# A change to a kernel

A Trainium2 kernel in Tile for eight cores. Each change is traced through the code before it is run; then its result is given, and at the end why.

## The inputs

From the reference program:

~~~python
kernel_name = 'mk_vit_tower_cls_d1_tok_img512_r4_086c2f'
~~~

The reference program's inputs, by name, type and shape, before any split over the cores:

~~~text
x: bfloat16 [64, 2, 104, 104]
cls_tok: bfloat16 [1, 1, 128]
L0_tok_gamma: bfloat16 [10, 104, 104]
L0_tok_beta: bfloat16 [10, 104, 104]
L0_tok_W: bfloat16 [128, 10, 8, 8]
L0_tok_b: bfloat16 [128]
L0_attn_Wq: bfloat16 [128, 128]
L0_attn_Wk: bfloat16 [128, 128]
L0_attn_Wv: bfloat16 [128, 128]
L0_attn_memory0: bfloat16 [128, 128]
L0_ffn_W: bfloat16 [7, 160, 160]
L0_ffn_b: bfloat16 [7, 160]
~~~

## The kernel

This version passes the check below.

~~~python
from concourse import mybir
import concourse.bass as bass
import concourse.tile as tile
import numpy as np
import ml_dtypes
from concourse.replica_groups import logical_to_physical_core_id, CoreAddress, get_dma_mask_from_physical
BF = mybir.dt.bfloat16
F32 = mybir.dt.float32
AL = mybir.AluOpType
AF = mybir.ActivationFunctionType
G = [list(range(8))]
AX = mybir.AxisListType.X
CH = [(0, 4), (4, 7), (7, 11), (11, 13)]
HALF = [(0, 7), (7, 13)]
PIECES = [(0, 4), (4, 7), (7, 13)]
GO = [0, 3, 4, 1, 2]
NPIX = 10.0 * 104 * 104
def input_shard_spec():
    return {}
def _consts():
    bf = ml_dtypes.bfloat16
    ca = np.zeros((128, 288), dtype=bf)
    for p in range(128):
        ca[p, p] = 1
    for s in range(2):
        for b in range(64):
            ca[64 * s + b, 128 + 2 * b + s] = 1
    for g in range(5):
        for c in range(2):
            for s in range(2):
                ca[g * 4 + c * 2 + s, 256 + c * 10 + g * 2 + s] = 1
    cb = np.zeros((128, 976), dtype=bf)
    for q in range(4):
        for k in range(2):
            for s in range(2):
                cb[q * 4 + k * 2 + s, (2 * q + s) * 64:(2 * q + s) * 64 + 64] = 1
    for p in range(128):
        cb[p, 512 + p % 64] = 1
        cb[p, 512 + 64 + p % 64] = 1
    cen = np.eye(128) - 1.0 / 128
    cb[:, 640:768] = cen.astype(bf)
    for b in range(64):
        cb[b, 768 + b] = 1
    cb[:, 832] = 1.0 / 128
    for q in range(4):
        for s in range(2):
            cb[:, 836 + q * 4 + s] = -1
            cb[:, 852 + q * 4 + 2 + s] = 1
    for q in range(16):
        for sx in range(2):
            cb[0, 896 + q * 4 + 2 + sx] = 1
    for c in range(2):
        for i in range(8):
            for j in range(8):
                px = c * 64 + i * 8 + j
                h = 0 if i < 4 else 1
                cb[px, 960 + h] = 1
                if j < 4:
                    cb[px, 960 + 4 + 2 + h] = 1
                else:
                    cb[px, 960 + 8 + 2 + h] = 1
    ct = np.zeros((8, 128, 144), dtype=bf)
    gm = np.ones((8, 128, 5, 13, 2), dtype=bf)
    for r in range(8):
        sr = min(2 * r, 11)
        for s in range(2):
            row = sr + s
            ok = (r <= 5) or (r == 6 and s == 1)
            for half in range(2):
                w = 1.0 if (row == 0 and half == 0) or (row == 12 and half == 1) else 2.0
                ct[r, 64 * s:64 * s + 64, half] = (1 + 2 * w) if ok else 0
                ct[r, 64 * s:64 * s + 64, 2 + half] = -w if ok else 0
            ct[r, 64 * s:64 * s + 64, 4] = 0.0 if ok else 1e30
            for c in range(2):
                for i in range(8):
                    for j in range(8):
                        px = c * 64 + i * 8 + j
                        for g in range(1, 5):
                            down = g >= 3
                            right = g in (2, 4)
                            if down and row == 0 and i < 4:
                                gm[r, px, g, :, s] = 0
                            if (not down) and row == 12 and i >= 4:
                                gm[r, px, g, :, s] = 0
                            if (not right) and j < 4:
                                gm[r, px, g, 0, s] = 0
                            if right and j >= 4:
                                gm[r, px, g, 12, s] = 0
    ct[:, :, 6:136] = gm.reshape(8, 128, 130)
    for r in range(8):
        ct[r, :, 136:136 + r] = 1
    return ca, cb, ct
def kernel(tc, ins, outs):
    nc = tc.nc
    out = outs[0]
    V, S, P, T = nc.vector, nc.scalar, nc.gpsimd, nc.tensor
    ET = mybir.EngineType
    ca_np, cb_np, ct_np = _consts()
    cad = nc.inline_tensor(ca_np, name="cad")
    cbd = nc.inline_tensor(cb_np, name="cbd")
    ctd = nc.inline_tensor(ct_np, name="ctd")
    with tc.sbuf_pool(name="sbuf", bufs=1) as pool, tc.psum_pool(name="pa", bufs=3) as ppa, tc.psum_pool(name="pb", bufs=3) as ppb, tc.psum_pool(name="pm", bufs=2) as pm:
        def sb(shape, dt, name):
            return pool.tile(shape, dt, name=name)
        def A(shape, dt, name):
            return ppa.tile(shape, dt, name=name, tag="a")
        def B(shape, dt, name):
            return ppb.tile(shape, dt, name=name, tag="b")
        def M(shape, dt, name):
            return pm.tile(shape, dt, name=name, tag="m")
        x = ins["x"][:, :, :, :].rearrange("b c i j -> b c (i j)")
        gb_in = [ins[n][:, :, :].rearrange("g i j -> g (i j)") for n in ("L0_tok_gamma", "L0_tok_beta")]
        xs = [sb([128, 8 + 1664 + 8], BF, f"xs{c}") for c in range(2)]
        xm = [t[:, 8:8 + 1664] for t in xs]
        wz = sb([128, 512], BF, "wz")
        gmr = [sb([20, 832], BF, f"gmr{k}") for k in range(2)]
        ca = sb([128, 288], BF, "ca")
        cb = sb([128, 976], BF, "cb")
        ct = sb([128, 144], BF, "ct")
        mi = sb([128, 7, 128], BF, "mi")
        W = sb([128, 640], BF, "W")
        W3 = sb([128, 4, 128], BF, "W3")
        brow = sb([1, 128], BF, "brow")
        ccol = sb([128, 1], BF, "ccol")
        crow = sb([64, 128], BF, "crow")
        wsq = sb([1, 2], F32, "wsq")
        sta = sb([128, 8, 2], F32, "sta")
        Sall = sb([128, 8, 128], BF, "Sall")
        oa = sb([128, 8, 13, 128], BF, "oa")
        o = sb([128, 13, 128], BF, "o")
        GX = {ET.PE, ET.Activation, ET.DVE, ET.Pool, ET.SP}
        def img(c, off, n):
            v = x[:, c, 0:n]
            return bass.AP(v.tensor, v.offset + off, [list(v.ap[0]), [1, n]])
        ncol = len(PIECES)
        with tc.collective(replica_groups=G, shared_outs=[sta[:], Sall[:], oa[:]], sems=2 + 2 * ncol) as cc, tc.manual_schedule(engines=GX):
            sems = cc.sems
            V.memset(xs[0][0:64, 0:424], 0.0)
            V.memset(xs[0][64:128, 0:8], 0.0)
            V.memset(xs[1][64:128, 1256:1680], 0.0)
            V.memset(xs[1][0:64, 1672:1680], 0.0)
            V.memset(xs[1][:, 0:8], 0.0)
            V.memset(xs[0][:, 1672:1680], 0.0)
            V.memset(wz[:], 0.0)
            for arm in tc.SwitchCoreId([ET.SP, ET.Activation], n=128):
                r = arm.logical % 8
                r0 = min(2 * r, 11) * 832
                D = nc.sync.dma_start
                D(out=xm[0][64:128], in_=img(0, r0 + 416, 1664))
                S.dma_start(out=gmr[0][:], in_=gb_in[0][:, r0:r0 + 1664].rearrange("g (s f) -> g s f", s=2))
                if r == 0:
                    D(out=xm[0][0:64, 416:1664], in_=img(0, r0, 1248))
                else:
                    D(out=xm[0][0:64], in_=img(0, r0 - 416, 1664))
                D(out=xm[1][0:64], in_=img(1, r0 - 416, 1664))
                n1 = 1248 if r >= 6 else 1664
                D(out=xm[1][64:128, 0:n1], in_=img(1, r0 + 416, n1))
                D(out=ct[:], in_=ctd[r])
                D(out=W[:], in_=ins["L0_tok_W"][:, :, :, :].rearrange("e c i j -> e (c i j)"))
                D(out=gmr[1][:], in_=gb_in[1][:, r0:r0 + 1664].rearrange("g (s f) -> g s f", s=2))
            P.dma_start(out=ca[:], in_=cad[:])
            nc.sync.dma_start(out=cb[:], in_=cbd[:])
            for i, n in enumerate(["L0_attn_Wq", "L0_attn_Wk", "L0_attn_Wv", "L0_attn_memory0"]):
                nc.sync.dma_start(out=W3[:, (0, 1, 3, 2)[i]], in_=ins[n][:, :])
            P.dma_start(out=crow[:], in_=ins["cls_tok"][0, :, :].broadcast_to([64, 128]))
            gt = sb([128, 5, 16, 2, 2], BF, "gt")
            V.memset(wsq[:], 1.0)
            eps7 = sb([128, 1], F32, "eps7")
            V.memset(eps7[:], 1e-7)
            V.memset(gt[:], 0.0)
            dum = M([128, 512], F32, "dum")
            def warm(n):
                for k in range(n):
                    T.matmul(dum[:], wz[:, 0:128], wz[:], start=True, stop=True)
            warm(7)
            S.activation(wsq[:, 1:2], wsq[:, 0:1], AF.Sqrt)
            ident = ca[:, 0:128]
            perm = ca[:, 128:256]
            selc = [ca[0:20, 256:266], ca[0:20, 266:276]]
            mk = cb[0:16, 0:512].rearrange("p (q b) -> p q b", b=64)
            cen = cb[:, 640:768]
            d64 = cb[:, 768:832]
            o128 = cb[:, 832:833]
            selk = [cb[:, 836:852], cb[:, 852:868]]
            krow = cb[0:1, 896:960]
            wcol = cb[:, 960:972].rearrange("p (k f) -> p k f", k=3)
            pf = sb([128, 8], F32, "pf")
            cf = sb([128, 128], F32, "cf")
            xp = sb([128, 13, 128], BF, "xp")
            xq = [sb([128, 14, 128], BF, f"xq{a}") for a in range(2)]
            def relay(eng, dst, w0, w1, row0, col0, c):
                n = w1 - w0
                base = 8 + row0 * 104 + col0 + 8 * w0
                src = xs[c][:, base:base + 7 * 104 + 8 * n]
                src = bass.AP(src.tensor, src.offset, [list(src.ap[0]), [8, n], [104, 8], [1, 8]])
                d = dst[:, w0:w1, 64 * c:64 * c + 64].rearrange("p w (i j) -> p w i j", i=8)
                (S.copy if eng is S else eng.tensor_copy)(d, src)
            gmx = [sb([20, 13, 64], BF, f"gmx{k}") for k in range(2)]
            def grelay(eng, k):
                eng.tensor_copy(gmx[k][:].rearrange("p w (i j) -> p w i j", j=8), gmr[k][:].rearrange("p (i w j) -> p w i j", i=8, w=13))
            gps = []
            def gtrans(k, gf=None):
                if gf is None:
                    gf = M([128, 160], F32, f"gps{k}")
                g = gf[:, 0:130].rearrange("p (j k) -> p j k", k=10)
                for j in range(13):
                    for c in range(2):
                        T.matmul(g[64 * c:64 * c + 64, j], gmx[k][:, j], selc[c], start=True, stop=True)
                gps.append((g, gf))
            gtm = sb([128, 5, 13, 2], BF, "gtm")
            def gview(k):
                return gps[k][0].rearrange("p j (g s) -> p g j s", s=2)
            st = sb([128, 2, 6], F32, "st")
            sqx = sb([128, 2, 128], BF, "sqx")
            (a0, b0), (a1, b1) = HALF
            grelay(P, 0)
            gtrans(0)
            warm(4)
            cls = sb([128, 64], BF, "cls")
            cst = sb([64, 8], F32, "cst")
            cj = sb([64, 128], F32, "cj")
            accs = sb([128, 2, 4], F32, "accs")
            junk = sb([128, 416], BF, "junk")
            junkv = sb([128, 416], BF, "junkv")
            def accum(k, h):
                S.activation(junk[:], xs[1][:, 424 + 416 * h:840 + 416 * h], (AF.Copy, AF.Square)[k], accum_out=accs[:, k, 2 + h:3 + h])
            for c in range(2):
                relay(V, xp, a0, b0, 4, 0, c)
                relay(V, xq[0], a0, b0 + 1, 0, -4, c)
                relay(V, xq[1], a0, b0 + 1, 8, -4, c)
                if c == 0:
                    relay(V, xp, a1, b1, 4, 0, c)
                    relay(P, xq[0], a1 + 1, b1 + 1, 0, -4, c)
                    relay(P, xq[1], a1 + 1, b1 + 1, 8, -4, c)
                    P.dma_start(out=brow[:], in_=ins["L0_tok_b"][:].unsqueeze(0))
                else:
                    relay(P, xp, a1, b1, 4, 0, c)
                    relay(P, xq[0], a1 + 1, b1 + 1, 0, -4, c)
                    relay(P, xq[1], a1 + 1, b1 + 1, 8, -4, c)
                if c == 1:
                    accum(1, 0)
                    accum(1, 1)
                    S.activation(sqx[:, 0:2], xp[:, 0:13:12], AF.Square)
                for h in range(2):
                    v = xs[c][:, 424 + 416 * h:840 + 416 * h]
                    i = 2 * c + h
                    if c == 0:
                        V.tensor_scalar(junkv[:], v, 1.0, 0.0, AL.mult, AL.add, accum_out=accs[:, 0, i:i + 1])
                    if c == 0:
                        S.activation(junk[:], v, AF.Square, accum_out=accs[:, 1, i:i + 1])
                if c == 0:
                    S.copy(gt[:, :, 0:13, 0, :], gview(0))
            V.tensor_tensor(gtm[:], gview(0), ct[:, 6:136].rearrange("p (g j s) -> p g j s", g=5, s=2), AL.mult)
            V.tensor_copy(pf[:], ct[:, 0:8])
            grelay(P, 1)
            P.dma_start(out=ccol[:], in_=ins["cls_tok"][0, :, :].rearrange("o e -> e o"), allow_slow_non_contiguous=True)
            gx = sb([128, 5, 13, 64, 2], BF, "gx")
            def trans(h, al, which, d):
                a, b = HALF[h]
                n = b - a
                if which == 0:
                    d[0] = al([128, n, 64, 2], BF, f"pe{h}")
                    for k in range(n):
                        T.matmul(d[0][:, k], xp[:, a + k], perm, is_transpose=True)
                else:
                    q = which - 1
                    d[which] = al([128, n + 1, 64, 2], BF, f"p{q}{h}")
                    for k in range(n + 1):
                        T.matmul(d[which][:, k], xq[q][:, a + k], perm, is_transpose=True)
            def srcs(h, d):
                n = HALF[h][1] - HALF[h][0]
                return [d[0][:, 0:n], d[2][:, 0:n], d[2][:, 1:n + 1], d[1][:, 0:n], d[1][:, 1:n + 1]]
            def gam(h, srcs, g):
                a, b = HALF[h]
                V.tensor_tensor(gx[:, g, a:b], srcs[g], gtm[:, g, a:b].unsqueeze(2).broadcast_to([128, b - a, 64, 2]), AL.mult)
            SS = sb([128, 2, 2, 128], BF, "SS")
            cv = [None] * 4
            def conv(c, al, gs):
                a, b = CH[c]
                if cv[c] is None:
                    cv[c] = al([128, b - a, 128], F32, f"cv{c}")
                for g in gs:
                    T.matmul(cv[c][:].rearrange("p j t -> p (j t)"), WT[:, g], gx[:, g, a:b].rearrange("p j b s -> p j s b"), start=(g == GO[0]), stop=False)
            d0, d1 = {}, {}
            WT = sb([128, 5, 128], BF, "WT")
            WX = sb([128, 2, 128], BF, "WX")
            MP = sb([128, 2, 128], BF, "MP")
            P0cT = MP[:, 1]
            MM = sb([128, 2, 128], BF, "MM")
            McT, Mc = MM[:, 0], MM[:, 1]
            WvT = sb([128, 128], BF, "WvT")
            Y = sb([128, 2, 128], BF, "Y")
            Y2 = sb([128, 128], BF, "Y2")
            GT = sb([128, 64], BF, "GT")
            GB = sb([16, 4, 128], BF, "GB")
            vcl = sb([1, 128], BF, "vcl")
            ucl = sb([128, 64], BF, "ucl")
            scl = sb([128, 128], BF, "scl")
            ocl = sb([64, 128], BF, "ocl")
            h2c = sb([64, 128], F32, "h2c")
            ch = sb([64, 4], F32, "ch")
            cjk = sb([64, 128], F32, "cjk")
            tot = sb([128, 2], F32, "tot")
            ms = sb([128, 10], F32, "ms")
            dg = sb([128, 2, 64], BF, "dg")
            srow = sb([16, 64], BF, "srow")
            St = sb([16, 8, 64], BF, "St")
            trans(0, A, 0, d0)
            wps = M([128, 5, 128], BF, "wps")
            for g in range(5):
                T.matmul(wps[:, g], W[:, 128 * g:128 * g + 128], ident, is_transpose=True)
            trans(0, A, 1, d0)
            trans(0, A, 2, d0)
            s0 = srcs(0, d0)
            S.copy(WT[:], wps[:])
            accum(0, 0)
            trans(1, B, 0, d1)
            tx = M([128, 2, 2, 128], F32, "tx")
            for q in range(2):
                T.matmul(tx[:, 0, q], xp[:, 12 * q], ident, start=True, stop=True)
            for q in range(2):
                T.matmul(tx[:, 1, q], sqx[:, q], ident, start=True, stop=True)
            S.copy(SS[:], tx[:])
            accum(0, 1)
            trans(1, B, 1, d1)
            for g in GO:
                gam(0, s0, g)
            conv(0, A, GO[0:3])
            gtile = M([128, 160], F32, "gps1")
            sf = gtile[:, 130:138].rearrange("p (k f) -> p k f", k=2)
            for k in range(2):
                for q in range(2):
                    T.matmul(sf[:, k], SS[:, k, q], wcol[:, q + 1], start=(q == 0), stop=(q == 1))
            tps = M([128, 2, 128], BF, "tps")
            T.matmul(tps[:, 0], W3[:, 2], ident, is_transpose=True)
            T.matmul(tps[:, 1], W3[:, 3], ident, is_transpose=True)
            S.copy(WX[:], tps[:])
            S.activation(cj[:], crow[:], AF.Copy, scale=1.0 / 128, accum_out=cst[:, 2:3])
            S.activation(cj[:], crow[:], AF.Square, accum_out=cst[:, 1:2])
            V.tensor_tensor(st[:, :, 4:6], sf[:, :, 2:4], pf[:, 2:4].unsqueeze(1).broadcast_to([128, 2, 2]), AL.mult)
            V.tensor_tensor(st[:, :, 0:4].rearrange("p k (c h) -> p k c h", c=2), accs[:].rearrange("p k (c h) -> p k c h", c=2), pf[:, 0:2].unsqueeze(1).unsqueeze(1).broadcast_to([128, 2, 2, 2]), AL.mult)
            sp = sb([128, 2], F32, "sp")
            V.tensor_reduce(sp[:], st[:], AX, AL.add)
            P.tensor_scalar(cf[:], cb[:, 512:640], 1.0 / NPIX, None, AL.mult)
            cc.remote_dma_broadcast_einops(sta[:], sp[:], remote_sem=sems[0], repeat="R p f -> S p R f")
            trans(1, B, 2, d1)
            gtrans(1, gtile)
            s1 = srcs(1, d1)
            S.copy(gt[:, :, 0:13, 1, :], gview(1))
            conv(1, A, GO[0:3])
            P.tensor_tensor(cst[:, 4:5], cst[:, 2:3], cst[:, 2:3], AL.mult)
            P.tensor_scalar(cst[:, 3:4], cst[:, 1:2], 1.0 / 128, 1e-5, AL.mult, AL.add)
            P.tensor_tensor(cst[:, 5:6], cst[:, 3:4], cst[:, 4:5], AL.subtract)
            for g in GO[0:3]:
                gam(1, s1, g)
            P.tensor_copy(cls[:], ccol[:].broadcast_to([128, 64]))
            GTp = M([128, 64], F32, "GTp")
            for g in range(5):
                T.matmul(GTp[:], WT[:, g], gt[:, g].rearrange("p j k s -> p (j k s)"), start=(g == 0), stop=False)
            T.matmul(GTp[:], brow[:], krow, start=False, stop=True)
            S.copy(GT[:], GTp[:])
            cc.wait_inc(sems[0], 16, acquire=[sta[:]])
            V.tensor_reduce(tot[:], sta[:].rearrange("p r k -> p k r"), AX, AL.add)
            gam(1, s1, GO[3])
            gam(1, s1, GO[4])
            sps = M([128, 512], F32, "sps")
            def fill(k):
                for _ in range(k):
                    T.matmul(sps[:, 320:512], wz[:, 0:128], wz[:, 0:192], start=True, stop=True)
            T.matmul(sps[:, 0:2], cf[:], tot[:], start=True, stop=True)
            S.copy(ms[:, 0:1], sps[:, 0:1])
            S.activation(ms[:, 8:9], sps[:, 0:1], AF.Square)
            S.activation(ms[:, 2:3], sps[:, 1:2], AF.Identity, bias=eps7[:])
            S.activation(ms[:, 1:2], ms[:, 8:9], AF.Sqrt, bias=ms[:, 2:3], scale=-1.0)
            P.tensor_scalar(dg[:, 0], d64, ms[:, 0:1], None, AL.mult)
            V.tensor_scalar(dg[:, 1], d64, ms[:, 1:2], None, AL.mult)
            conv(0, A, GO[3:5])
            GBp = M([16, 4, 128], BF, "GBp")
            for c, (a, b) in enumerate(CH):
                T.matmul(GBp[:, c], GT[:, 4 * a:4 * a + 16], ident, is_transpose=True)
            conv(1, A, GO[3:4])
            V.tensor_tensor(ms[:, 3:4], ms[:, 1:2], ms[:, 1:2], AL.mult)
            V.scalar_tensor_tensor(ms[:, 5:6], ms[:, 3:4], 1e-5, pf[:, 4:5], AL.mult, AL.add)
            for k in range(2):
                T.matmul(sps[0:16, 64:128], selk[k], dg[:, k], start=(k == 0), stop=(k == 1))
            S.copy(srow[:], sps[0:16, 64:128])
            conv(1, A, GO[4:5])
            S.copy(GB[:], GBp[:])
            conv(2, A, GO[0:3])
            V.tensor_tensor(St[:], mk, srow[:].unsqueeze(1).broadcast_to([16, 8, 64]), AL.mult)
            V.reciprocal(ms[:, 7:8], ms[:, 3:4])
            V.reciprocal(cst[:, 5:6], cst[:, 5:6])
            P.tensor_scalar(cst[:, 6:7], cst[:, 5:6], 64.0, None, AL.mult)
            epc = ms[:, 5:6]
            hX = sb([128, 13, 128], BF, "hX")
            Ux = sb([128, 13, 128], BF, "Ux")
            sq = sb([128, 13, 128], BF, "sq")
            ht = sb([128, 13, 128], BF, "ht")
            hz = sb([128, 13, 128], BF, "hz")
            vv = sb([128, 13, 128], BF, "vv")
            t1 = sb([128, 13], F32, "t1")
            t2 = sb([128, 13], F32, "t2")
            e2 = sb([128, 13], F32, "e2")
            vs = sb([128, 13], F32, "vs")
            rsd = sb([128, 13], F32, "rsd")
            zd = sb([128, 13], F32, "zd")
            St_b = sb([128, 128], BF, "St_b")
            T0b = sb([128, 128], BF, "T0b")
            def corr(c):
                n = CH[c][1] - CH[c][0]
                T.matmul(cv[c][:].rearrange("p j t -> p (j t)"), GB[:, c], St[:, 0:2 * n], start=False, stop=True)
            corr(0)
            corr(1)
            mps = M([128, 2, 128], F32, "mps")
            T.matmul(mps[:, 0], W3[:, 0], W3[:, 1], start=True, stop=True)
            T.matmul(mps[:, 1], W3[:, 0], WX[:, 0], start=True, stop=True)
            conv(2, A, GO[3:5])
            corr(2)
            stb = B([128, 512], F32, "stb")
            stp = stb[:, 0:26].rearrange("p (k j) -> p k j", k=2)
            vp = [None] * 4
            tp = [None] * 2
            def tok(c):
                a, b = CH[c]
                for j in range(a, b):
                    T.matmul(tp[c // 2][:, j - CH[c // 2 * 2][0]], hX[:, j], ident, is_transpose=True)
                for j in range(a, b):
                    T.matmul(vp[c][:, j - a], hX[:, j], WvT[:], start=True, stop=True)
            def stats(c):
                a, b = CH[c]
                for j in range(a, b):
                    T.matmul(sps[:, 448 + j:449 + j], hX[:, j], o128, start=True, stop=True)
                for j in range(a, b):
                    T.matmul(stp[:, 1, j:j + 1], sq[:, j], o128, start=True, stop=True)
            def chain(a, b):
                S.activation(t1[:, a:b], stp[:, 0, a:b], AF.Square)
                V.scalar_tensor_tensor(t2[:, a:b], stp[:, 1, a:b], epc, t1[:, a:b], AL.add, AL.subtract)
                V.reciprocal(vs[:, a:b], t2[:, a:b])
            def vsc(c):
                a, b = CH[c]
                V.tensor_tensor(vv[:, a:b], vp[c][:], vs[:, a:b].unsqueeze(2).broadcast_to([128, b - a, 128]), AL.mult)
            def hte(eng, c):
                a, b = CH[c]
                q0 = CH[c // 2 * 2][0]
                (S.copy if eng is S else V.tensor_copy)(ht[:, a:b], tp[c // 2][:, a - q0:b - q0])
            def tacc(c):
                a, b = CH[c]
                for j in range(a, b):
                    T.matmul(Tp[:, 0:128], ht[:, j], vv[:, j], start=(j == 0), stop=(j == 12))
            def uproj(c, al):
                a, b = CH[c]
                up = al([128, b - a, 128], F32, f"up{c}")
                T.matmul(up[:].rearrange("p j t -> p (j t)"), McT, hX[:, a:b].rearrange("p j t -> p (j t)"), start=True, stop=True)
                return up
            def hxe(eng, c):
                a, b = CH[c]
                (S.copy if eng is S else V.tensor_copy)(hX[:, a:b], cv[c][:])
            def sqe(eng, c):
                a, b = CH[c]
                if eng is S:
                    S.activation(sq[:, a:b], cv[c][:], AF.Square)
                else:
                    eng.tensor_tensor(sq[:, a:b], hX[:, a:b], hX[:, a:b], AL.mult)
            pos = [None] * 4
            offm = {}
            scal = [A, A, A]
            def scores(grps, eng):
                ncols = sum((CH[c][1] - CH[c][0] - jj) * 64 for c, jj in grps)
                nm = f"{grps[0][0]}_{grps[0][1]}"
                scp = A([128, ncols], F32, f"scp{nm}")
                scs = sb([128, ncols], BF, f"scs{nm}")
                off = 0
                for c, jj in grps:
                    a, b = CH[c]
                    n = b - a
                    w = (n - jj) * 64
                    for s in range(2):
                        T.matmul(scp[64 * s:64 * s + 64, off:off + w], hX[:, a + jj, 64 * s:64 * s + 64], Ux[:, a + jj:b, 64 * s:64 * s + 64], start=True, stop=True)
                    for q in range(jj, n):
                        offm[(c, jj, q)] = (scs, off + 64 * (q - jj))
                    off += w
                (S.copy if eng is S else V.tensor_copy)(scs[:], scp[:])
            def fbase(c):
                a, b = CH[c]
                for j in range(b - a):
                    for s in range(2):
                        rhs = D[:, c - 1, s] if c else T0b[:]
                        if c or s:
                            T.matmul(pos[c][64 * s:64 * s + 64, j], Ux[:, a + j, 64 * s:64 * s + 64], rhs, start=False, stop=False)
            def apply_(c):
                a, b = CH[c]
                for j in range(b - a):
                    for jj in range(j + 1):
                        scs, off = offm[(c, jj, j)]
                        for s in range(2):
                            T.matmul(pos[c][64 * s:64 * s + 64, j], scs[64 * s:64 * s + 64, off:off + 64], vv[64 * s:64 * s + 64, a + jj], start=False, stop=False)
            def resid(c, al):
                a, b = CH[c]
                pos[c] = al([128, b - a, 128], F32, f"po{c}")
                T.matmul(pos[c][:].rearrange("p j t -> p (j t)"), ident, hz[:, a:b].rearrange("p j t -> p (j t)"), start=True, stop=False)
            Pb = sb([128, 128], BF, "Pb")
            bn = sb([128, 13, 6], F32, "bn")
            f = sb([128, 8, 13], F32, "f")
            sm = sb([128, 13, 2], F32, "sm")
            def pfin(c):
                a, b = CH[c]
                for j in range(b - a):
                    T.matmul(pos[c][:, j], hX[:, a + j], Pb[:], start=False, stop=(j == b - a - 1))
            def bstat(c):
                a, b = CH[c]
                return [lambda j=j: V.bn_stats(bn[:, j], pos[c][:, j - a]) for j in range(a, b)]
            def small(a, b):
                q = slice(a, b)
                return [
                    lambda: V.tensor_tensor(f[:, 1, q], bn[:, q, 1], bn[:, q, 4], AL.subtract),
                    lambda: V.tensor_tensor(sm[:, q], bn[:, q, 1:3], bn[:, q, 4:6], AL.add),
                    lambda: V.scalar_tensor_tensor(f[:, 1, q], f[:, 1, q], 32.0, f[:, 1, q], AL.mult, AL.mult),
                    lambda: V.tensor_tensor(f[:, 3, q], sm[:, q, 1], e2[:, q], AL.add),
                    lambda: V.tensor_tensor(f[:, 3, q], f[:, 3, q], f[:, 1, q], AL.add),
                    lambda: V.reciprocal(f[:, 3, q], f[:, 3, q]),
                    lambda: S.activation(f[:, 4, q], f[:, 3, q], AF.Sqrt, scale=128.0)]
            def small2(a, b):
                q = slice(a, b)
                return [
                    lambda: V.scalar_tensor_tensor(f[:, 5, q], sm[:, q, 0], -0.5, f[:, 4, q], AL.mult, AL.mult),
                    lambda: V.tensor_tensor(f[:, 4, q], f[:, 4, q], rsd[:, q], AL.add)]
            def fin(c, engs):
                a, b = CH[c]
                for j in range(len(engs)):
                    if engs[j] is None:
                        continue
                    A_, B_ = f[:, 4, a + j:a + j + 1], f[:, 5, a + j:a + j + 1]
                    if engs[j] is S:
                        S.activation(o[:, a + j], pos[c][:, j], AF.Identity, bias=B_, scale=A_)
                    else:
                        V.tensor_scalar(o[:, a + j], pos[c][:, j], A_, B_, AL.mult, AL.add)
            def run(*ls):
                ls = [list(l) for l in ls]
                while any(ls):
                    for l in ls:
                        if l:
                            l.pop(0)()
            def chain0(a, b):
                V.tensor_copy(t1[:, a:b], stp[:, 0, a:b])
                V.scalar_tensor_tensor(t1[:, a:b], t1[:, a:b], -1.0, t1[:, a:b], AL.mult, AL.mult)
            def chain(a, b):
                V.scalar_tensor_tensor(t2[:, a:b], stp[:, 1, a:b], epc, t1[:, a:b], AL.add, AL.add)
                V.reciprocal(vs[:, a:b], t2[:, a:b])
            def means(c):
                for j in range(*CH[c]):
                    T.matmul(sps[:, 448 + j:449 + j], hX[:, j], o128, start=True, stop=True)
            def sqs(c):
                for j in range(*CH[c]):
                    T.matmul(stp[:, 1, j:j + 1], sq[:, j], o128, start=True, stop=True)
            def hzv(a, b):
                V.tensor_tensor(hz[:, a:b], ht[:, a:b], zd[:, a:b].unsqueeze(2).broadcast_to([128, b - a, 128]), AL.mult)
            hxe(S, 0)
            S.copy(Y[:], mps[:])
            hxe(S, 1)
            hxe(S, 2)
            sqe(V, 0)
            sqe(V, 1)
            sqe(V, 2)
            conv(3, B, GO)
            corr(3)
            mp2 = M([128, 3, 128], F32, "mp2")
            T.matmul(mp2[:, 0], Y[:, 0], cen, start=True, stop=True)
            T.matmul(mp2[:, 1], cen, Y[:, 1], start=True, stop=True)
            T.matmul(mp2[:, 2], cen, WX[:, 1], start=True, stop=True)
            for c in range(3):
                means(c)
            hxe(S, 3)
            S.activation(WvT[:], mp2[:, 2], AF.Copy, scale=0.01)
            S.copy(Y2[:], mp2[:, 0])
            for c in range(3):
                sqs(c)
            tp[0] = A([128, 7, 128], BF, "tpA")
            vp[0] = A([128, 4, 128], F32, "vp0")
            vp[1] = A([128, 3, 128], F32, "vp1")
            sqe(V, 3)
            for j in range(0, 7):
                T.matmul(tp[0][:, j], hX[:, j], ident, is_transpose=True)
            means(3)
            sqs(3)
            S.activation(t1[:], sps[:, 448:461], AF.Square)
            S.copy(P0cT, mp2[:, 1])
            V.scalar_tensor_tensor(t2[:], stp[:, 1], epc, t1[:], AL.add, AL.subtract)
            V.reciprocal(vs[:], t2[:])
            for j in range(0, 4):
                T.matmul(vp[0][:, j], hX[:, j], WvT[:], start=True, stop=True)
            vsc(0)
            mp3 = M([128, 2, 128], F32, "mp3")
            T.matmul(mp3[:, 0], Y2[:], cen, start=True, stop=True)
            T.matmul(mp3[:, 1], cen, Y2[:], start=True, stop=True)
            T.matmul(sps[0:1, 128:256], ccol[:], WvT[:], start=True, stop=True)
            S.copy(ht[:, 0:7], tp[0][:])
            S.copy(MM[:], mp3[:])
            P.tensor_tensor(mi[:], Mc.unsqueeze(1).broadcast_to([128, 7, 128]), ct[:, 136:143].unsqueeze(2).broadcast_to([128, 7, 128]), AL.mult)
            S.activation(vcl[:], sps[0:1, 128:256], AF.Copy, scale=cst[0:1, 6:7])
            for j in range(4, 7):
                T.matmul(vp[1][:, j - 4], hX[:, j], WvT[:], start=True, stop=True)
            vsc(1)
            tp[1] = B([128, 6, 128], BF, "tpB")
            vp[2] = B([128, 4, 128], F32, "vp2")
            vp[3] = stb[:, 256:512].rearrange("p (j e) -> p j e", j=2)
            for j in range(7, 13):
                T.matmul(tp[1][:, j - 7], hX[:, j], ident, is_transpose=True)
            T.matmul(sps[:, 256:320], McT, cls[:], start=True, stop=True)
            T.matmul(sps[:, 320:448], crow[0:1], vcl[:], start=True, stop=True)
            for j in range(7, 11):
                T.matmul(vp[2][:, j - 7], hX[:, j], WvT[:], start=True, stop=True)
            for j in range(11, 13):
                T.matmul(vp[3][:, j - 11], hX[:, j], WvT[:], start=True, stop=True)
            S.copy(ht[:, 7:13], tp[1][:])
            V.tensor_copy(scl[:], sps[:, 320:448])
            V.tensor_copy(ucl[:], sps[:, 256:320])
            vsc(2)
            for j in (11, 12):
                S.activation(vv[:, j], vp[3][:, j - 11], AF.Copy, scale=vs[:, j:j + 1])
            Tp = M([128, 512], F32, "Tp")
            def tfill(k):
                for _ in range(k):
                    T.matmul(Tp[:, 128:512], wz[:, 0:128], wz[:, 0:384], start=False, stop=False)
            D = sb([128, 4, 2, 128], BF, "D")
            def facc(s, c):
                for j in range(*CH[c]):
                    T.matmul(Fp[s][:, c], ht[64 * s:64 * s + 64, j], vv[64 * s:64 * s + 64, j], start=(j == CH[c][0]), stop=(j == CH[c][1] - 1), skip_group_check=True)
            tacc(0)
            up0 = uproj(0, A)
            V.tensor_copy(Ux[:, 0:4], up0[:])
            S.activation(zd[:], t2[:], AF.Sqrt, scale=ms[:, 7:8])
            for j in range(7, 13):
                P.tensor_scalar(hz[:, j], ht[:, j], zd[:, j:j + 1], None, AL.mult)
            tacc(1)
            Fp = [M([128, 4, 128], F32, "Fp0")]
            facc(0, 0)
            facc(0, 1)
            tacc(2)
            tacc(3)
            S.copy(St_b[:], Tp[:, 0:128])
            cc.remote_dma_broadcast_einops(Sall[:], St_b[:], remote_sem=sems[1], repeat="R p f -> S p R f")
            scores([(0, 0), (0, 1)], S)
            facc(0, 2)
            facc(0, 3)
            S.copy(D[:, :, 0], Fp[0][:])
            hzv(0, 4)
            scores([(0, 2), (0, 3)], V)
            V.tensor_tensor(D[:, 1, 0], D[:, 0, 0], D[:, 1, 0], AL.add)
            V.tensor_tensor(D[:, 2, 0], D[:, 1, 0], D[:, 2, 0], AL.add)
            V.tensor_tensor(T0b[:], D[:, 2, 0], D[:, 3, 0], AL.add)
            S.activation(cst[:, 7:8], cst[:, 5:6], AF.Sqrt)
            resid(0, B)
            up1 = uproj(1, A)
            S.copy(Ux[:, 4:7], up1[:])
            apply_(0)
            fbase(0)
            scores([(1, 0), (1, 1), (1, 2)], S)
            V.tensor_scalar(e2[:], t2[:], 1.28e-3, None, AL.mult)
            hzv(4, 7)
            pxp = M([128, 128], F32, "pxp")
            T.matmul(pxp[:], Mc, scl[:], start=True, stop=False)
            T.matmul(pxp[:], ident, P0cT, start=False, stop=False)
            cc.wait_inc(sems[1], 16, acquire=[Sall[:]])
            for k in range(7):
                T.matmul(pxp[:], mi[:, k], Sall[:, k], start=False, stop=(k == 6))
            S.copy(Pb[:], pxp[:])
            pfin(0)
            run(bstat(0))
            Fp.append(A([128, 3, 128], F32, "Fp1"))
            for c in range(3):
                facc(1, c)
            up2 = uproj(2, A)
            S.copy(D[:, 0:3, 1], Fp[1][:])
            S.copy(Ux[:, 7:11], up2[:])
            P.tensor_tensor(D[:, 0, 1], D[:, 0, 1], T0b[:], AL.add)
            P.tensor_tensor(D[:, 1, 1], D[:, 0, 1], D[:, 1, 1], AL.add)
            P.tensor_tensor(D[:, 2, 1], D[:, 1, 1], D[:, 2, 1], AL.add)
            S.activation(rsd[:], vs[:], AF.Sqrt)
            resid(1, B)
            apply_(1)
            run(small(0, 4))
            run(small2(0, 4))
            fin(0, [S, S, S, S])
            up3 = uproj(3, A)
            V.tensor_copy(Ux[:, 11:13], up3[:])
            fbase(1)
            pfin(1)
            scores([(2, 0), (2, 1)], V)
            run(bstat(1))
            scores([(2, 2), (2, 3), (3, 0), (3, 1)], V)
            cp2 = M([64, 128], F32, "cp2")
            T.matmul(cp2[:], cls[:], P0cT, start=True, stop=False)
            T.matmul(cp2[:], ucl[:], scl[:], start=False, stop=True)
            V.scalar_tensor_tensor(h2c[:], cp2[:], cst[:, 7:8], crow[:], AL.mult, AL.add)
            resid(2, B)
            fbase(2)
            apply_(2)
            pfin(2)
            run(small(4, 7))
            run(bstat(2))
            run(small2(4, 7))
            fin(1, [S, S, S])
            resid(3, A)
            fbase(3)
            apply_(3)
            pfin(3)
            run(bstat(3))
            run(small(7, 13))
            cb6 = sb([64, 6], F32, "cb6")
            V.bn_stats(cb6[:], h2c[:])
            V.bn_aggr(ch[:, 0:2], cb6[:])
            run(small2(7, 13))
            fin(2, [S, S, S, S])
            P.tensor_scalar(ch[:, 1:2], ch[:, 1:2], 1e-5, None, AL.add)
            V.reciprocal(ch[:, 1:2], ch[:, 1:2])
            fin(3, [V, V])
            S.activation(ch[:, 2:3], ch[:, 1:2], AF.Sqrt)
            outv = out[:, :, :]
            V.tensor_scalar(ch[:, 3:4], ch[:, 0:1], ch[:, 2:3], None, AL.mult)
            V.tensor_scalar(ch[:, 2:3], ch[:, 2:3], 1.0, None, AL.add)
            V.tensor_scalar(ocl[:], h2c[:], ch[:, 2:3], ch[:, 3:4], AL.mult, AL.subtract)
            for arm in tc.SwitchCoreId([ET.Pool, ET.SP], n=128):
                me = arm.logical % 8
                base = arm.logical - me
                tgt = logical_to_physical_core_id(base, 0)
                if me == 0:
                    cc.wait_entry_barrier(synchronizes=[oa[:]])
                    def store(eng, src, r0, r1, a, b):
                        if r0 == 6:
                            eng.dma_start(out=outv[:, 157 + a:157 + b, :], in_=src[64:128, a:b])
                            return
                        ov = outv[:, 0:1, :]
                        dims = [[13 * 128, 2], [170 * 128, 64]]
                        if r1 > r0 + 1:
                            dims.append([26 * 128, r1 - r0])
                        dst = bass.AP(ov.tensor, ov.offset + (1 + 26 * r0 + a) * 128, dims + [[1, (b - a) * 128]])
                        eng.dma_start(out=dst, in_=src)
                    def own(k):
                        a, b = PIECES[k]
                        store(nc.sync, o[:, a:b].rearrange("p t e -> p (t e)"), 0, 1, a, b)
                    own(0)
                    own(1)
                    for k, (a, b) in enumerate(PIECES):
                        for far in range(2):
                            rs = [1, 2, 3] if not far else [4, 5, 6]
                            tot_inc = 0
                            for r in rs:
                                m = get_dma_mask_from_physical(logical_to_physical_core_id(base + r, 0), tgt)
                                tot_inc += bin(m).count("1")
                            cc.wait_inc(sems[2 + 2 * k + far], tot_inc, acquire=[oa[:, rs[0]:rs[-1] + 1, a:b]])
                            for r in rs:
                                store(P if r in (3, 5, 6) else nc.sync, oa[:, r] if r == 6 else oa[:, r, a:b].rearrange("p t e -> p (t e)"), r, r + 1, a, b)
                        if k == 0:
                            own(2)
                    nc.sync.dma_start(out=outv[:, 0, :], in_=ocl[:])
                elif me <= 6:
                    far = 1 if me >= 4 else 0
                    myp = logical_to_physical_core_id(arm.logical, 0)
                    pa = CoreAddress.from_physical(tgt)
                    mask = get_dma_mask_from_physical(myp, tgt)
                    for k, (a, b) in enumerate(PIECES):
                        cc.remote_dma(oa[:, me, a:b], o[:, a:b], remote_sem=sems[2 + 2 * k + far], pid=pa.pnc, routing_id=pa.rid, dma_engine_mask=mask)
~~~

## The check

Each version is built for the chip and then run in the instruction-level simulator with its race detector on. The run must end, and the outputs must be finite and agree with the reference within bounds. A version can fail by a data race, a semaphore race, a deadlock, NaN or inf, wrong values, a read of memory that it has not written, or a refusal by the build. The simulator fills memory that was never written with NaN and refuses most reads of bytes that still belong to an earlier tile. Tile gives a tile its slot at its first write; tiles of one tag take their slots in the order in which the code first writes them, while other ready work may be reordered; a deadlock over slots is found when the kernel is built.

## Change 1, to the kernel above

~~~diff
--- before.py
+++ after.py
@@ -567,60 +567,53 @@
             T.matmul(mp2[:, 0], Y[:, 0], cen, start=True, stop=True)
             T.matmul(mp2[:, 1], cen, Y[:, 1], start=True, stop=True)
             T.matmul(mp2[:, 2], cen, WX[:, 1], start=True, stop=True)
-            for c in range(3):
+            hxe(S, 3)
+            for c in range(4):
                 means(c)
-            hxe(S, 3)
             S.activation(WvT[:], mp2[:, 2], AF.Copy, scale=0.01)
             S.copy(Y2[:], mp2[:, 0])
-            for c in range(3):
+            S.activation(t1[:], sps[:, 448:461], AF.Square)
+            sqe(V, 3)
+            for c in range(4):
                 sqs(c)
+            V.scalar_tensor_tensor(t2[:], stp[:, 1], epc, t1[:], AL.add, AL.subtract)
+            V.reciprocal(vs[:], t2[:])
             tp[0] = A([128, 7, 128], BF, "tpA")
             vp[0] = A([128, 4, 128], F32, "vp0")
             vp[1] = A([128, 3, 128], F32, "vp1")
-            sqe(V, 3)
-            for j in range(0, 7):
-                T.matmul(tp[0][:, j], hX[:, j], ident, is_transpose=True)
-            means(3)
-            sqs(3)
-            S.activation(t1[:], sps[:, 448:461], AF.Square)
-            S.copy(P0cT, mp2[:, 1])
-            V.scalar_tensor_tensor(t2[:], stp[:, 1], epc, t1[:], AL.add, AL.subtract)
-            V.reciprocal(vs[:], t2[:])
             for j in range(0, 4):
                 T.matmul(vp[0][:, j], hX[:, j], WvT[:], start=True, stop=True)
             vsc(0)
+            for j in range(0, 7):
+                T.matmul(tp[0][:, j], hX[:, j], ident, is_transpose=True)
+            S.copy(P0cT, mp2[:, 1])
+            S.copy(ht[:, 0:7], tp[0][:])
             mp3 = M([128, 2, 128], F32, "mp3")
             T.matmul(mp3[:, 0], Y2[:], cen, start=True, stop=True)
             T.matmul(mp3[:, 1], cen, Y2[:], start=True, stop=True)
-            T.matmul(sps[0:1, 128:256], ccol[:], WvT[:], start=True, stop=True)
-            S.copy(ht[:, 0:7], tp[0][:])
-            S.copy(MM[:], mp3[:])
-            P.tensor_tensor(mi[:], Mc.unsqueeze(1).broadcast_to([128, 7, 128]), ct[:, 136:143].unsqueeze(2).broadcast_to([128, 7, 128]), AL.mult)
-            S.activation(vcl[:], sps[0:1, 128:256], AF.Copy, scale=cst[0:1, 6:7])
             for j in range(4, 7):
                 T.matmul(vp[1][:, j - 4], hX[:, j], WvT[:], start=True, stop=True)
             vsc(1)
+            S.copy(MM[:], mp3[:])
+            P.tensor_tensor(mi[:], Mc.unsqueeze(1).broadcast_to([128, 7, 128]), ct[:, 136:143].unsqueeze(2).broadcast_to([128, 7, 128]), AL.mult)
             tp[1] = B([128, 6, 128], BF, "tpB")
             vp[2] = B([128, 4, 128], F32, "vp2")
             vp[3] = stb[:, 256:512].rearrange("p (j e) -> p j e", j=2)
             for j in range(7, 13):
                 T.matmul(tp[1][:, j - 7], hX[:, j], ident, is_transpose=True)
-            T.matmul(sps[:, 256:320], McT, cls[:], start=True, stop=True)
-            T.matmul(sps[:, 320:448], crow[0:1], vcl[:], start=True, stop=True)
+            S.copy(ht[:, 7:13], tp[1][:])
             for j in range(7, 11):
                 T.matmul(vp[2][:, j - 7], hX[:, j], WvT[:], start=True, stop=True)
             for j in range(11, 13):
                 T.matmul(vp[3][:, j - 11], hX[:, j], WvT[:], start=True, stop=True)
-            S.copy(ht[:, 7:13], tp[1][:])
-            V.tensor_copy(scl[:], sps[:, 320:448])
-            V.tensor_copy(ucl[:], sps[:, 256:320])
             vsc(2)
-            for j in (11, 12):
-                S.activation(vv[:, j], vp[3][:, j - 11], AF.Copy, scale=vs[:, j:j + 1])
+            vsc(3)
+            T.matmul(sps[0:1, 128:256], ccol[:], WvT[:], start=True, stop=True)
+            S.activation(vcl[:], sps[0:1, 128:256], AF.Copy, scale=cst[0:1, 6:7])
+            S.activation(zd[:], t2[:], AF.Sqrt, scale=ms[:, 7:8])
+            for j in range(7, 13):
+                P.tensor_scalar(hz[:, j], ht[:, j], zd[:, j:j + 1], None, AL.mult)
             Tp = M([128, 512], F32, "Tp")
-            def tfill(k):
-                for _ in range(k):
-                    T.matmul(Tp[:, 128:512], wz[:, 0:128], wz[:, 0:384], start=False, stop=False)
             D = sb([128, 4, 2, 128], BF, "D")
             def facc(s, c):
                 for j in range(*CH[c]):
@@ -628,92 +621,94 @@
             tacc(0)
             up0 = uproj(0, A)
             V.tensor_copy(Ux[:, 0:4], up0[:])
-            S.activation(zd[:], t2[:], AF.Sqrt, scale=ms[:, 7:8])
-            for j in range(7, 13):
-                P.tensor_scalar(hz[:, j], ht[:, j], zd[:, j:j + 1], None, AL.mult)
             tacc(1)
-            Fp = [M([128, 4, 128], F32, "Fp0")]
-            facc(0, 0)
-            facc(0, 1)
+            T.matmul(sps[:, 256:320], McT, cls[:], start=True, stop=True)
+            T.matmul(sps[:, 320:448], crow[0:1], vcl[:], start=True, stop=True)
+            S.copy(ucl[:], sps[:, 256:320])
+            S.copy(scl[:], sps[:, 320:448])
             tacc(2)
             tacc(3)
             S.copy(St_b[:], Tp[:, 0:128])
             cc.remote_dma_broadcast_einops(Sall[:], St_b[:], remote_sem=sems[1], repeat="R p f -> S p R f")
+            hzv(0, 4)
             scores([(0, 0), (0, 1)], S)
-            facc(0, 2)
-            facc(0, 3)
+            Fp = [M([128, 4, 128], F32, "Fp0")]
+            for c in range(4):
+                facc(0, c)
             S.copy(D[:, :, 0], Fp[0][:])
-            hzv(0, 4)
             scores([(0, 2), (0, 3)], V)
+            resid(0, B)
+            up1 = uproj(1, A)
+            S.copy(Ux[:, 4:7], up1[:])
             V.tensor_tensor(D[:, 1, 0], D[:, 0, 0], D[:, 1, 0], AL.add)
             V.tensor_tensor(D[:, 2, 0], D[:, 1, 0], D[:, 2, 0], AL.add)
             V.tensor_tensor(T0b[:], D[:, 2, 0], D[:, 3, 0], AL.add)
-            S.activation(cst[:, 7:8], cst[:, 5:6], AF.Sqrt)
-            resid(0, B)
-            up1 = uproj(1, A)
-            S.copy(Ux[:, 4:7], up1[:])
             apply_(0)
             fbase(0)
+            up2 = uproj(2, A)
+            V.tensor_copy(Ux[:, 7:11], up2[:])
             scores([(1, 0), (1, 1), (1, 2)], S)
-            V.tensor_scalar(e2[:], t2[:], 1.28e-3, None, AL.mult)
-            hzv(4, 7)
+            up3 = uproj(3, A)
+            V.tensor_copy(Ux[:, 11:13], up3[:])
             pxp = M([128, 128], F32, "pxp")
             T.matmul(pxp[:], Mc, scl[:], start=True, stop=False)
             T.matmul(pxp[:], ident, P0cT, start=False, stop=False)
+            V.tensor_scalar(e2[:], t2[:], 1.28e-3, None, AL.mult)
+            hzv(4, 7)
             cc.wait_inc(sems[1], 16, acquire=[Sall[:]])
             for k in range(7):
                 T.matmul(pxp[:], mi[:, k], Sall[:, k], start=False, stop=(k == 6))
             S.copy(Pb[:], pxp[:])
             pfin(0)
-            run(bstat(0))
             Fp.append(A([128, 3, 128], F32, "Fp1"))
             for c in range(3):
                 facc(1, c)
-            up2 = uproj(2, A)
             S.copy(D[:, 0:3, 1], Fp[1][:])
-            S.copy(Ux[:, 7:11], up2[:])
             P.tensor_tensor(D[:, 0, 1], D[:, 0, 1], T0b[:], AL.add)
             P.tensor_tensor(D[:, 1, 1], D[:, 0, 1], D[:, 1, 1], AL.add)
             P.tensor_tensor(D[:, 2, 1], D[:, 1, 1], D[:, 2, 1], AL.add)
-            S.activation(rsd[:], vs[:], AF.Sqrt)
+            run(bstat(0))
+            run(small(0, 4)[:-1])
             resid(1, B)
             apply_(1)
-            run(small(0, 4))
+            scores([(2, 0), (2, 1)], S)
+            scores([(2, 2), (2, 3), (3, 0), (3, 1)], S)
+            S.activation(cst[:, 7:8], cst[:, 5:6], AF.Sqrt)
+            S.activation(rsd[:], vs[:], AF.Sqrt)
+            run(small(0, 4)[-1:])
             run(small2(0, 4))
             fin(0, [S, S, S, S])
-            up3 = uproj(3, A)
-            V.tensor_copy(Ux[:, 11:13], up3[:])
             fbase(1)
             pfin(1)
-            scores([(2, 0), (2, 1)], V)
             run(bstat(1))
-            scores([(2, 2), (2, 3), (3, 0), (3, 1)], V)
+            run(small(4, 7))
             cp2 = M([64, 128], F32, "cp2")
             T.matmul(cp2[:], cls[:], P0cT, start=True, stop=False)
             T.matmul(cp2[:], ucl[:], scl[:], start=False, stop=True)
-            V.scalar_tensor_tensor(h2c[:], cp2[:], cst[:, 7:8], crow[:], AL.mult, AL.add)
             resid(2, B)
             fbase(2)
             apply_(2)
             pfin(2)
-            run(small(4, 7))
-            run(bstat(2))
-            run(small2(4, 7))
-            fin(1, [S, S, S])
             resid(3, A)
             fbase(3)
             apply_(3)
             pfin(3)
+            b2 = bstat(2)
+            run(b2[:2])
+            run(small2(4, 7))
+            fin(1, [S, S, S])
+            run(b2[2:])
             run(bstat(3))
             run(small(7, 13))
+            V.scalar_tensor_tensor(h2c[:], cp2[:], cst[:, 7:8], crow[:], AL.mult, AL.add)
+            run(small2(7, 13))
+            fin(2, [S, S, S, S])
+            fin(3, [V, V])
             cb6 = sb([64, 6], F32, "cb6")
             V.bn_stats(cb6[:], h2c[:])
             V.bn_aggr(ch[:, 0:2], cb6[:])
-            run(small2(7, 13))
-            fin(2, [S, S, S, S])
-            P.tensor_scalar(ch[:, 1:2], ch[:, 1:2], 1e-5, None, AL.add)
+            V.tensor_scalar(ch[:, 1:2], ch[:, 1:2], 1e-5, None, AL.add)
             V.reciprocal(ch[:, 1:2], ch[:, 1:2])
-            fin(3, [V, V])
             S.activation(ch[:, 2:3], ch[:, 1:2], AF.Sqrt)
             outv = out[:, :, :]
             V.tensor_scalar(ch[:, 3:4], ch[:, 0:1], ch[:, 2:3], None, AL.mult)
~~~

### Trace

1. The diff, in order.
 - `hxe(S, 3)` moves ahead of `means`, and `means`/`sqs` now cover four chunks. Buffers: `hX`, the sps bank (columns 448:461) and the stb bank (13:26).
 - t1, t2 and vs move earlier. The first vp0 write now precedes the first tpA write (tag a). The mp3 block (tag m) moves after tpA.
 - The `ht[:, 7:13]` copy moves ahead of vp2. `vsc(3)` on VectorE replaces two ScalarE activations. The vcl matmul, zd and hz 7:13 move; the uncalled `tfill` goes.
 - The ucl/scl matmuls and copies move after `tacc(1)`, and the copies are on ScalarE. Fp0 opens after `St_b`.
 - resid(0), up1, up2 and up3 move earlier. The 2_0 and 2_2 scores are evacuated by ScalarE. `small`, `bstat(2)`, h2c and the class tail are reordered.

2. Statistics. Does any of the 13 columns get read before it is written? TensorE order is conv(3), corr(3), mp2, means 0..3, sqs 0..3. ScalarE order is hxe 0, Y, hxe 1, hxe 2, hxe 3, WvT, Y2, t1. `means(3)` reads `hX[:, 11:13]`, written by `hxe(S, 3)`, whose source cv3 is complete at `corr(3)`. `S.activation(t1[:], sps[:, 448:461], AF.Square)` follows all 13 mean matmuls. `sqe(V, 3)` precedes `sqs(3)` in the code, and t2 follows the last sqs. Chunks 0, 2 and 3 write columns 448..451, 455..458 and 459..460; chunk 1 fills 452..454. All are covered.

3. Do the start flags hurt in the shared banks? The Trainium skill on PSUM says a first matmul clears written-bits over its whole bank on the touched quadrants, not the data. Every sps or stb matmul here is a one-instruction group with `start=True, stop=True`, so no open sum is lost. The two-instruction selk group in sps ends much earlier.

4. Tag m, two slots. sps holds one from the mean step until scl is copied. The other passes GBp, mps, mp2, mp3, Tp. mp3 needs mp2 released by WvT, Y2 and P0cT. P0cT sits on ScalarE behind t1, and t1 needs only means, which TensorE issues before mp3. Tp needs mp3 released by `S.copy(MM[:], mp3[:])`; ahead of that on ScalarE is `ht[:, 0:7]`, needing tpA, already issued. Fp0 comes after `S.copy(ucl...)`, `S.copy(scl...)` and `St_b`, whose matmuls all precede it on TensorE. pxp then takes a slot freed by St_b, and cp2 one freed by the D copy or Pb. No cycle over m.

5. Tag a, three slots, by first writes: cv0, cv1, cv2, vp0, tpA, vp1, up0, scp0_0, scp0_2, up1, up2, scp1_0, up3, Fp1, scp2_0, scp2_2, po3.
 - First: vp0, tpA and vp1 follow the hxe copies of cv0..cv2; sqe reads hX, not cv.
 - Middle: up0 needs vsc(0); scp0_0 needs the ht copy; scp0_2 needs vsc(1); up1 needs the Ux 0:4 copy; up2 needs the scs0_0 copy on ScalarE, queued behind St_b only.
 - Later: scp1_0 needs the scs0_2 copy on VectorE; up3 needs Ux 4:7 on ScalarE, which follows the D copy of Fp0, all issued before.
 - Last: Fp1 needs Ux 7:11 on VectorE; scp2_0 needs scs1_0; scp2_2 needs Ux 11:13; po3 needs the D copy of Fp1.
 Each release waits only on earlier TensorE work.

6. Tag b, three slots: cv3, stb, tpB, vp2, po0, po1, po2. vp2 needs cv3 released by hxe 3. po0 to po2 need tpB (ht copy), vp2 (vsc(2)) and stb. stb's last reads are t2 and `vsc(3)`, both ahead of `hzv(0, 4)` on VectorE. po3 is in A, so none waits on a `fin`.

7. Is `vsc(3)` legal? `vp[3]` is a `[128, 2, 128]` view of stb, `vs[:, 11:13]` broadcasts to the same shape, and the output `vv[:, 11:13]` is SBUF. Only one input lies in PSUM, as the skill's PSUM page requires of VectorE. The value equals the old scale activation.

8. Tp: `tacc(0)` opens with start at j=0 and `tacc(3)` closes at j=12. The matmuls interleaved with it go to up0 and sps, other banks. The sum survives. vcl is written before the scl outer product reads it, and crow and cls were loaded earlier.

9. Chunk 0 output. resid(0) reads hz 0:4, written by `hzv(0, 4)`, which follows zd and `ht[:, 0:7]`. `apply_(0)` needs scs0_0 and scs0_2, both before it. `fbase(0)` reads T0b after the three D additions. All four facc chunks of half 0 precede the D copy, and each facc group closes before the next opens.

10. Chunks 1 to 3. scp1_0 reads Ux 4:7 after its copy; 2_0 reads Ux 7:11 and 2_2 reads Ux 7:13, both copied by VectorE before the semaphore wait. Widths are 448 and 384 fp32, within 512. hz 4:7 is now ahead of the wait. `fbase(2)` and `fbase(3)` read D entries made by the GpSimd additions after the half-1 D copy.

11. Semaphore `sems[1]`: St_b is still broadcast once, before `cc.wait_inc(sems[1], 16, ...)`. What stands before the send depends on local work only: on GpSimd mi and hz 7:13, on ScalarE zd. The increments and the waited value stay as they were.

12. Normalisation tail. `small(0, 4)[:-1]` drops only the Sqrt, which `[-1:]` runs later, after rsd. `small2(0, 4)` then adds rsd into f4. For 4:7, `small` runs after `bstat(1)` and `small2` after two pieces of `bstat(2)`; the pieces `b2[:2]` and `b2[2:]` make all four. `small(7, 13)` follows bstat 2 and 3, `small2` follows it, then fin(2) and fin(3). e2 precedes the first `small`.

13. Class row. h2c reads cp2 (complete), `cst[:, 7:8]` (Sqrt issued earlier) and crow. bn_stats and bn_aggr follow h2c, and the epsilon addition moves to VectorE on SBUF. The final ocl order stands.

14. Does a concurrent read of one PSUM bank arise, such as fin(1) on ScalarE beside bn_stats on VectorE? They touch po1 and po2, different banks. The sps reads beside TensorE writes are same-tile accesses that Tile orders by bank.

15. Weighing: no unwritten read, slot cycle or broken accumulation emerged. The riskiest new access is the late release of sps while Tp is open; it is closed by `S.copy(scl[:], sps[:, 320:448])` standing before Fp0's first matmul, with Tp already in mp3's slot. The forecast is a pass.

Verdict before the run: it passes the check (chance of passing: 85 in 100).

### Result

The version passed the check.

## Why change 1 passed

A near version read memory that it had not written, or went out of bounds:

~~~text
concourse.bass_interp.WorkerFailure: Worker process crashed during simulation: 1 (exit code 1), 2 (exit code 1), 3 (exit code 1), 4 (exit code 1), 5 (exit code 1), 6 (exit code 1), 7 (exit code 1), 8 (exit code 1)
Worker 1 raised RuntimeError: Attempt to read data for sbuf tensor hX_1450 (id: 66) accessed memory that's uninitialized
(The other workers' errors are in this exception's `raised`, and on stderr.)
~~~

From that version to this one:

~~~diff
--- before.py
+++ after.py
@@ -568,7 +568,7 @@
             T.matmul(mp2[:, 1], cen, Y[:, 1], start=True, stop=True)
             T.matmul(mp2[:, 2], cen, WX[:, 1], start=True, stop=True)
+            hxe(S, 3)
             for c in range(4):
                 means(c)
-            hxe(S, 3)
             S.activation(WvT[:], mp2[:, 2], AF.Copy, scale=0.01)
             S.copy(Y2[:], mp2[:, 0])
~~~

The change widens the mean step from three chunks to four, and `means(3)` reads `hX[:, 11:13]` as the stationary operand of `T.matmul(sps[:, 448 + j:449 + j], hX[:, j], o128, ...)` for j = 11 and 12. The only writer of those columns is `hxe(S, 3)`, the ScalarE copy out of `cv[3]`. In this version the line `hxe(S, 3)` stands directly before `for c in range(4):`, so the write is traced first and Tile, which derives dependencies from the access history, makes the matmuls wait for it.

The near version differs in that line alone: the copy stands after the loop. There the two matmuls of chunk 3 are traced before any write of columns 11 and 12, so no read-after-write edge exists, and the simulator stops with a read of uninitialized `hX`. The message names the tensor but not the instruction; the loop is all that stands between the two places of the copy, and within it only `means(3)` touches columns 11 and 12, so `means(3)` is the reader.

In the kernel before the change the loop was `for c in range(3)`, with `hxe(S, 3)` after it and `means(3)` later still, so the old place of the copy was safe. The rule comes from the code and the message: a write must precede, in code order, the read that depends on it.

On a chip. No chip run of this version is shown, and a pass in the simulator leaves that open.

The trace in hindsight. Step 2 decided it: it names `hxe(S, 3)` as the writer of `hX[:, 11:13]` ahead of `means(3)`, with cv3 complete at `corr(3)`. The column counts there recount correctly: 448..451, 452..454, 455..458, 459..460, 13 in all.

Step 15 is misweighted: "The riskiest new access is the late release of sps" passes over the read that the near version shows failing.

Step 11 is false in "What stands before the send depends on local work only": `St_b` depends on the statistics, through `epc` and `tot`, on the peers' `sta` pushes, under `cc.wait_inc(sems[0], 16, acquire=[sta[:]])`. That wait is unchanged. The pass shows that the build found no deadlock over slots, as steps 4 to 6 conclude.

Smaller slips change nothing in the result. Step 1 says that the mp3 block "moves after tpA", but it stood after the tpA transposes before the change too; what is new is that it follows the `ht[:, 0:7]` copy. Step 5 has the scs0_0 copy "queued behind St_b only", but the zd activation and the ucl and scl copies also stand ahead of it on ScalarE.

Step 10 says that "2_2 reads Ux 7:13", but those score matmuls read `Ux` 9:13. Its "hz 4:7 is now ahead of the wait" is no change, since `hzv(4, 7)` stood before `cc.wait_inc(sems[1], 16, ...)` already, and that call holds no engine: later accesses to `Sall` wait for the count. Of the D entries that `fbase(2)` and `fbase(3)` read, only those of half 1 come from the GpSimd additions; those of half 0 come from VectorE.

To carry over. When a change widens a loop of reads over chunks, as from `range(3)` to `range(4)`, check that the write of the added chunk stands before the loop in the code.
